# A change to a kernel

A Trainium2 kernel in raw Bass. Each change is traced through the code before it is run; then its result is given, and at the end why.

## The inputs

The reference program's inputs, by name, type and shape:

~~~text
L0_attn_hidden_states: float32 [8, 2048, 256]
L0_attn_w_q: float32 [256, 256]
L0_attn_w_k: float32 [256, 256]
L0_attn_w_v: float32 [256, 256]
L0_attn_w_o: float32 [256, 256]
L0_attn_gate: float32 [1]
L0_attn_memory: float32 [256, 256]
L0_attn_memory_norm: float32 [256]
L0_ffn_W_up: float32 [1024, 256]
L0_ffn_W_down: float32 [256, 1024]
L0_ffn_W_q: float32 [512, 256]
L0_ffn_keys: float32 [4, 64, 2, 64]
L0_ffn_down_embed: float32 [1024, 256]
L0_ffn_up_embed: float32 [1024, 256]
~~~

## The kernel

This version passes the check below. Parts that the changes do not touch are left out, as marked.

~~~python
import concourse.bass as bass
from concourse import mybir
from contextlib import ExitStack
def sandwich_kernel(nc, hidden, w_q, w_k, w_v, w_o, gate, memory, memory_norm,
                    W_up, W_down, W_rq, keys, down_embed, up_embed, out):
    fp32 = mybir.dt.float32
    fp32r = mybir.dt.float32r
    ALU = mybir.AluOpType
    ACT = mybir.ActivationFunctionType
    AX = mybir.AxisListType
    BATCH, SEQ, D = hidden.shape
    P = 128
    DC = D // P
    TILES = BATCH * SEQ // P
    CHUNKS = SEQ // P
    INNER = W_up.shape[0]
    IC = INNER // P
    HEADS, NKEYS, SIDES, KDIM = keys.shape
    GROUPS = SIDES * HEADS
    EXPERTS = down_embed.shape[0]
    EC = EXPERTS // P
    XIN = EXPERTS // NKEYS
    TOP = 8
    HALF = 512
    LAST_IN = EXPERTS - 1
    NEAR, WIDE = 2, 2
    FAR = TOP - NEAR
    NCAND = NEAR * TOP + FAR * WIDE
    LN_EPS = 1e-5
    EPS = 1e-6
    SLOTS = 4
# ... lines 32 to 34 left out
    with ctx:
        def sb(name, shape, dt=fp32):
            return ctx.enter_context(nc.sbuf_tensor(name, shape, dt))
        def sem(name):
            return ctx.enter_context(nc.semaphore(name))
        keys_in = sb("keys_in", [NKEYS, HEADS, SIDES, KDIM])
        row_in = sb("row_in", [1, 1 + D])
        HIGH, LOW = range(2)
        def halves(name, shape):
            return sb(name + "_high", shape, fp32r), sb(name + "_low", shape, fp32r)
        wqT, wkT, woT, memT = (sb(n, [P, DC, D]) for n in ("wqT", "wkT", "woT", "memT"))
        wvo = sb("wvo", [P, DC, D])
        mem_x = sb("mem_x", [P, DC, D + 1])
        wupT = sb("wupT", [P, DC, INNER])
        deT = halves("deT", [P, DC, EXPERTS])
        wdownT = sb("wdownT", [P, IC, D])
        ue = sb("ue", [P, EC, D])
        keysT = sb("keysT", [KDIM, GROUPS, NKEYS])
        route = halves("route", [P, DC, GROUPS * NKEYS])
        ident = sb("ident", [P, P])
# ... lines 55 to 61 left out
        x_mid = sb("x_mid", [P, SLOTS, D])
        x_out = sb("x_out", [P, D])
# ... lines 64 to 67 left out
        xn1, xn2, ln_o, ln_y, mix = (sb(n, [P, D]) for n in ("xn1", "xn2", "ln_o", "ln_y", "mix"))
        xn1T, xn2F = (sb(n, [P, DC, P]) for n in ("xn1T", "xn2F"))
        xn2T = halves("xn2T", [P, DC, P])
        eqk = sb("eqk", [P, 2 * DC, P])
        rqk = sb("rqk", [P, 2 * DC, P])
        sig = sb("sig", [P, 2 * DC, P])
        z_add = sb("z_add", [P, DC])
        v_one = sb("v_one", [P, D + 1])
        sk_nat = sb("sk_nat", [P, D])
        at = sb("at", [P, P])
# ... lines 78 to 80 left out
        state = sb("state", [P, BATCH, DC, D + 1])
        scores = sb("scores", [P, GROUPS, NKEYS])
        top = sb("top", [P, GROUPS, TOP])
        x_key = sb("x_key", [P, HEADS, TOP], mybir.dt.uint32)
        clamped = sb("clamped", [P, HEADS, NCAND])
        cand = sb("cand", [P, HEADS, NCAND])
        best = sb("best", [P, HEADS, TOP])
        neg_max = sb("neg_max", [P, HEADS])
        NC = HEADS * NCAND
        cdif = sb("cdif", [P, NC + HEADS * TOP])
# ... lines 91 to 99 left out
        wexp = sb("wexp", [P, HEADS, EXPERTS])
        y_sb = sb("y_sb", [P, D])
        hT = sb("hT", [P, IC, P])
        gT = sb("gT", [P, EC, P])
# ... lines 104 to 110 left out
        bank = [ctx.enter_context(nc.psum_tensor(f"bank{n}", [P, HALF], fp32)) for n in range(8)]
        t_ps = bank[0][:, 0:D]
        sk_ps = bank[0][:, D:2 * D]
        qk_ps = ds_ps = bank[1]
        y_ps = bank[2][:, 0:D]
        mem_ps = bank[3][:, 0:D + 1]
        at_ps = bank[3][:, HALF - P:HALF]
        v_ps = bank[4][:, 0:D]
        num_ps = bank[4][:, 0:D + 1]
        sc_ps = bank[5]
        d_ps = (bank[6], bank[7])
        g_ps = (bank[5], bank[6])
        u_ps = (bank[7], bank[5])
        s_w = sem("weights_in")
        s_const = sem("constants_ready")
        s_set_ps = sem("setup_in_psum")
# ... lines 127 to 131 left out
        s_stored = sem("x_stored")
# ... lines 133 to 147 left out
        (s_hT, s_wexp, s_wlast, s_wadd, s_pair, s_g_ps, s_gT, s_yh, s_y_ps, s_y, s_ln_y, s_out) = (
            sem(n) for n in (
                "hidden_halves_ready", "head_weights_ready", "last_expert_weight", "last_expert_added", "head_pairs_summed",
                "expert_weights_T_in_psum", "expert_weights_T_ready", "hidden_used", "y_in_psum", "y_ready",
                "y_normed", "x_out_ready"))
        LN_X, LN_O, LN_M, LN_Y = range(4)
# ... lines 154 to 157 left out
        def wait(eng, s, value):
            if not isinstance(value, int) or value > 0:
                eng.wait_ge(s, value)
        def alone(eng):
            eng.wait_ge(s_const, 1)
        STAGES = 5
        def pipeline(eng, body):
            def peeled(step):
                body(*(t if 0 <= t < TILES else None for t in range(step, step - STAGES, -1)))
            FIRST = STAGES
            for step in range(FIRST):
                peeled(step)
            with eng.Fori(FIRST, TILES) as i:
                body(i, i - 1, i - 2, i - 3, i - 4)
            for step in range(TILES, TILES + STAGES - 1):
                peeled(step)
        def slot(t):
            return t % SLOTS if isinstance(t, int) else t & (SLOTS - 1)
        def seq_of(t):
            return t % BATCH if isinstance(t, int) else t & (BATCH - 1)
        def chunk_of(t):
            return t // BATCH if isinstance(t, int) else (t >> (BATCH.bit_length() - 1)) & (CHUNKS - 1)
        def square_blocks(w):
            return [w[:, rc, dc * P:(dc + 1) * P] for dc in range(DC) for rc in range(DC)]
        def tall_blocks(w, dc, half):
            return [w[:, rc, dc * P:(dc + 1) * P] for rc in range(4 * half, 4 * half + 4)]
        def flat(wT):
            return wT[:, :, :].rearrange("p c n -> p (c n)")
# ... lines 186 to 190 left out
        for pair in range(IC // 2):
            turned.append(([wdown_in[:, dc, ic * P:(ic + 1) * P] for ic in (2 * pair, 2 * pair + 1) for dc in range(DC)],
                           wdownT[:, 2 * pair:2 * pair + 2, :].rearrange("p c n -> p (c n)"), None))
        TURNED = len(turned)
        SET_KEYS, SET_WVO, SET_MEM, SET_ROUTE, SET_GATE = TURNED, TURNED + 1, TURNED + 2, TURNED + 3, TURNED + 3 + DC
        SET_ALL = SET_GATE + 1
# ... lines 197 to 199 left out
        LOADS = 12
        block = ctx.enter_context(nc.Block())
        @block.sync
        def _(sp):
            for dst, src in ((wo_in, w_o), (mem_in, memory), (wq_in, w_q), (wk_in, w_k), (wv_in, w_v),
                             (wup_in, W_up), (de_in, down_embed), (wdown_in, W_down), (ue, up_embed)):
                sp.dma_start(dst[:, :, :], src.rearrange("(c p) n -> p c n", p=P)).then_inc(s_w, 16)
            sp.dma_start(wrq_in[:, :, :], W_rq.rearrange("(g n) d -> n g d", n=KDIM)).then_inc(s_w, 16)
            sp.dma_start(keys_in[:, :, :, :], keys.rearrange("h k s n -> k h s n")).then_inc(s_w, 16)
            sp.dma_start(row_in[:, 0:1], gate.rearrange("(a n) -> a n", a=1)).then_inc(s_w, 16)
            sp.dma_start(row_in[:, 1:1 + D], memory_norm.rearrange("(a n) -> a n", a=1)).then_inc(s_mem_x, 16)
            for dc in range(DC):
                sp.dma_start(mem_x[:, dc, D:D + 1],
                             memory_norm[dc * P:(dc + 1) * P].rearrange("(p a) -> p a", a=1)).then_inc(s_mem_x, 16)
            def load(t):
                wait(sp, s_xmid, t - SLOTS + 1)
                alone(sp)
                wait(sp, s_x, 16 * t)
                alone(sp)
                sp.dma_start(x_in[:, slot(t), :], x_tiles[:, chunk_of(t), seq_of(t), :]).then_inc(s_x, 16)
            def store(t):
                sp.wait_ge(s_out, t + 1)
                alone(sp)
                sp.dma_start(out_tiles[:, chunk_of(t), seq_of(t), :], x_out[:, :]).then_inc(s_stored, 16)
            for t in range(SLOTS):
                load(t)
            with sp.Fori(SLOTS, TILES) as i:
                load(i)
                store(i - SLOTS)
            for t in range(TILES - SLOTS, TILES):
                store(t)
            sp.wait_ge(s_stored, 16 * TILES)
        @block.gpsimd
        def _(pool):
            nc.gpsimd.memset(ident[:, :], 0.0).then_inc(s_const, 1)
            nc.gpsimd.memset(causal[:, :], 1.0).then_inc(s_const, 1)
            nc.gpsimd.memset(minus_half[:, :], -0.5).then_inc(s_const, 1)
            nc.gpsimd.memset(ln_eps[:, :], LN_EPS).then_inc(s_const, 1)
            nc.gpsimd.memset(ones_row[:, :], 1.0).then_inc(s_const, 1)
            nc.gpsimd.memset(v_one[:, D:D + 1], 1.0).then_inc(s_const, 1)
            for b in range(BATCH):
                nc.gpsimd.memset(state[:, b, :, :], 0.0).then_inc(s_state, 1)
            pool.wait_ge(s_const, 6)
            nc.gpsimd.affine_select(out=ident[:, :], in_=ident[:, :], compare_op=ALU.not_equal, fill=1.0, base=0,
                                    pattern=[[-1, P]], channel_multiplier=1).then_inc(s_const, 1)
            nc.gpsimd.affine_select(out=causal[:, :], in_=causal[:, :], compare_op=ALU.is_ge, fill=0.0, base=0,
                                    pattern=[[1, P]], channel_multiplier=-1).then_inc(s_const, 1)
            pool.wait_ge(s_const, 8)
            def inverse_std(n, t):
                pool.wait_ge(s_mv[n], t + 1)
                nc.gpsimd.tensor_tensor(var_eps[:, n:n + 1], mv[:, n, 1:2], ln_eps[:, :], ALU.add).then_inc(s_veps[n], 1)
                pool.wait_ge(s_veps[n], t + 1)
                nc.gpsimd.tensor_tensor(rstd[:, n:n + 1], var_eps[:, n:n + 1], minus_half[:, :], ALU.pow).then_inc(s_rstd[n], 1)
            def low_half(full, high_low, s_full, s_high, s_used, used, done, t):
                pool.wait_ge(s_full, t + 1)
                pool.wait_ge(s_high, t + 1)
                wait(pool, s_used, used)
                nc.gpsimd.tensor_tensor(flat(high_low[LOW]), flat(full), flat(high_low[HIGH]).bitcast(fp32),
                                        ALU.subtract).then_inc(done, 1)
            def body(n, a, f, g, h):
                if n is not None:
                    inverse_std(LN_X, n)
                if f is not None:
                    low_half(xn2F, xn2T, s_xn2F, s_xn2T, s_d_ps, 2 * f, s_xn2L, f)
                if h is not None:
                    inverse_std(LN_Y, h)
                if g is not None:
                    pool.wait_ge(s_wlast, g + 1)
                    pool.wait_ge(s_wexp, HEADS * g + 1)
                    nc.gpsimd.tensor_tensor(wexp[:, 0, LAST_IN:], wexp[:, 0, LAST_IN:], w_last[:, :], ALU.add).then_inc(s_wadd, 1)
                    pool.wait_ge(s_wadd, g + 1)
                    for k in range(0, HEADS, 2):
                        pool.wait_ge(s_wexp, HEADS * g + k + 2)
                        nc.gpsimd.tensor_tensor(wexp[:, k, :], wexp[:, k, :], wexp[:, k + 1, :], ALU.add).then_inc(s_pair, 1)
                if f is not None:
                    pool.wait_ge(s_sc, f + 1)
                    for k in range(HEADS):
                        wait(pool, s_sel, HEADS * f - HEADS + k + 1)
                        wait(pool, s_prob, HEADS * f - HEADS + k + 1)
                        nc.gpsimd.tensor_tensor(
                            sums[:, k, :, :],
                            scores[:, k, 0:XIN].unsqueeze(2).broadcast_to([P, XIN, NKEYS]),
                            scores[:, HEADS + k, :].unsqueeze(1).broadcast_to([P, XIN, NKEYS]),
                            ALU.add).then_inc(s_sum, 1)
                if a is not None:
                    inverse_std(LN_O, a)
                    inverse_std(LN_M, a)
            pipeline(pool, body)
        @block.tensor
        def _(pe):
# ... lines 290 to 292 left out
            def setup_bank(n):
                wait(pe, s_set_sb, n - 7)
                wait(pe, s_set_low, sum(k <= n - 8 for k in split_steps))
                return bank[n % 8]
# ... lines 297 to 323 left out
            nc.tensor.matmul(setup_bank(SET_GATE)[:, 0:1 + D], ones_row[:, :], row_in[:, :],
                             start=True, stop=True).then_inc(s_set_ps, 1)
            pe.wait_ge(s_set_sb, SET_ALL)
            pe.wait_ge(s_set_low, len(split))
            pe.wait_ge(s_gate, 6)
            def halves_product(out, lhs, rhs, low_ready):
                terms = [(HIGH, HIGH), (LOW, HIGH), (HIGH, LOW)]
                for k, (i, j) in enumerate(terms):
                    if k == 1:
                        low_ready()
                    for c in range(DC):
                        last = nc.tensor.matmul(out, lhs(i, c), rhs(j, c), start=(k == 0 and c == 0),
                                                stop=(k == 2 and c == DC - 1))
                return last
            def body(n, a, f, g, h):
                def low2():
                    pe.wait_ge(s_xn2L, f + 1)
                if f is not None:
# ... lines 342 to 345 left out
                    for c in range(DC):
                        last = nc.tensor.transpose(t_ps[:, c * P:(c + 1) * P], xn2[:, c * P:(c + 1) * P], ident[:, :])
                    last.then_inc(s_xn2T_ps, 1)
                if g is not None:
                    wait(pe, s_y, g)
                    pe.wait_ge(s_hT, 2 * g + 2)
                    for ic in range(IC):
                        last = nc.tensor.matmul(y_ps, hT[:, ic, :], wdownT[:, ic, :], start=(ic == 0), stop=False)
                    last.then_inc(s_yh, 1)
                if f is not None:
                    pe.wait_ge(s_xn2T, f + 1)
                    wait(pe, s_hT, 2 * f)
                    halves_product(sc_ps[:, :], lambda i, c: xn2T[i][:, c, :], lambda j, c: route[j][:, c, :],
                                   low2).then_inc(s_sc_ps, 1)
                    wait(pe, s_gT, 2 * f - 2)
                    for half in range(2):
                        halves_product(d_ps[half][:, :], lambda i, c: xn2T[i][:, c, :],
                                       lambda j, c: deT[j][:, c, half * HALF:(half + 1) * HALF],
                                       low2).then_inc(s_d_ps, 1)
                if a is not None:
                    pe.wait_ge(s_xn1T, a + 1)
                    wait(pe, s_sig, a)
# ... lines 368 to 377 left out
                    for c in range(DC):
                        last = nc.tensor.matmul(v_ps, xn1T[:, c, :], wvo[:, c, :], start=(c == 0), stop=(c == DC - 1))
                    last.then_inc(s_v_ps, 1)
                if g is not None:
                    pe.wait_ge(s_pair, HEADS // 2 * (g + 1))
                    wait(pe, s_gT, 2 * g)
                    for half in range(2):
                        if f is not None:
                            pe.wait_ge(*((s_sc, f + 1), (s_d, 2 * f + 1))[half])
                        for k in range(4):
                            e = 4 * half + k
                            for h in range(0, HEADS, 2):
                                last = nc.tensor.matmul(g_ps[half][:, k * P:(k + 1) * P], wexp[:, h, e * P:(e + 1) * P],
                                                        ident[:, :], is_transpose=True, start=(h == 0), stop=(h == HEADS - 2))
                        last.then_inc(s_g_ps, 1)
                if a is not None:
                    pe.wait_ge(s_sig, a + 1)
                    wait(pe, s_sk, a)
# ... lines 396 to 408 left out
                    pe.wait_ge(s_at, a + 1)
                    nc.tensor.matmul(num_ps, at[:, :], v_one[:, :], start=False, stop=True).then_inc(s_num_ps, 1)
                    for c in range(DC):
                        last = nc.tensor.matmul(mem_ps, sig[:, c, :], mem_x[:, c, :], start=(c == 0), stop=(c == DC - 1))
# ... lines 413 to 415 left out
                        last = nc.tensor.matmul(ds_ps[:, c * D:(c + 1) * D], sk_nat[:, c * P:(c + 1) * P], v_one[:, 0:D],
                                                start=True, stop=True)
                    last.then_inc(s_ds_ps, 1)
                if f is not None:
                    for half in range(2):
                        if half == 0:
                            pe.wait_ge(s_d, 2 * f + 2)
                        elif g is not None:
                            pe.wait_ge(s_gT, 2 * g + 1)
                        else:
                            pe.wait_ge(s_sc, f + 1)
                        pe.wait_ge(s_xn2F, f + 1)
                        for k in range(4):
                            ic = 4 * half + k
                            for c in range(DC):
                                last = nc.tensor.matmul(u_ps[half][:, k * P:(k + 1) * P], wupT[:, c, ic * P:(ic + 1) * P],
                                                        xn2F[:, c, :], start=(c == 0), stop=(c == DC - 1))
                        last.then_inc(s_u_ps, 1)
                if n is not None:
                    pe.wait_ge(s_xn1, n + 1)
                    if f is not None:
                        pe.wait_ge(s_xn2F, f + 1)
                    wait(pe, s_xn1T, n)
                    wait(pe, s_sk, n)
                    for c in range(DC):
                        last = nc.tensor.transpose(t_ps[:, c * P:(c + 1) * P], xn1[:, c * P:(c + 1) * P], ident[:, :])
                    last.then_inc(s_xn1T_ps, 1)
                if g is not None:
                    pe.wait_ge(s_gT, 2 * g + 2)
                    for e in range(EC):
                        last = nc.tensor.matmul(y_ps, gT[:, e, :], ue[:, e, :], start=False, stop=(e == EC - 1))
                    last.then_inc(s_y_ps, 1)
            pipeline(pe, body)
        @block.scalar
        def _(act):
            for n, (_, dst, _) in enumerate(turned):
                act.wait_ge(s_set_ps, n + 1)
                nc.scalar.copy(dst, bank[n % 8][:, :]).then_inc(s_set_sb, 1)
            act.wait_ge(s_set_ps, SET_KEYS + 1)
            nc.scalar.copy(keysT[:, :, :], bank[SET_KEYS % 8][0:KDIM, :].rearrange("p (g n) -> p g n", n=NKEYS)).then_inc(s_set_sb, 1)
            act.wait_ge(s_set_ps, SET_WVO + 1)
            nc.scalar.copy(flat(wvo), bank[SET_WVO % 8][:, :]).then_inc(s_set_sb, 1)
            act.wait_ge(s_set_ps, SET_MEM + 1)
            nc.scalar.copy(mem_x[:, :, 0:D], bank[SET_MEM % 8][:, :].rearrange("p (c n) -> p c n", n=D)).then_inc(s_set_sb, 1)
            for dc in range(DC):
                act.wait_ge(s_set_ps, SET_ROUTE + dc + 1)
                nc.scalar.copy(route[HIGH][:, dc, :], bank[(SET_ROUTE + dc) % 8][:, :]).then_inc(s_set_sb, 1)
            act.wait_ge(s_set_ps, SET_GATE + 1)
            nc.scalar.activation(gtmp[:, 0:1], bank[SET_GATE % 8][:, 0:1], ACT.Exp, scale=-1.0).then_inc(s_set_sb, 1)
            def body(n, a, f, g, h):
                def up_silu(half):
                    act.wait_ge(s_u_ps, 2 * f + 1 + half)
                    wait(act, s_yh, f)
                    nc.scalar.activation(hT[:, 4 * half:4 * half + 4, :].rearrange("p c n -> p (c n)"),
                                         u_ps[half][:, :], ACT.Silu).then_inc(s_hT, 1)
                def head_silu(t, h):
                    act.wait_ge(s_zexp, HEADS * t + h + 1)
                    wait(act, s_g_ps, 2 * t)
                    nc.scalar.activation(wexp[:, h, :], zexp[:, h, :], ACT.Silu).then_inc(s_wexp, 1)
                def down_copy(half):
                    act.wait_ge(s_d_ps, 2 * f + 1 + half)
                    wait(act, s_sel, HEADS * f)
                    wait(act, s_zlast, f)
                    nc.scalar.copy(down[:, half * HALF:(half + 1) * HALF], d_ps[half][:, :]).then_inc(s_d, 1)
                def gT_copy(half):
                    act.wait_ge(s_g_ps, 2 * g + 1 + half)
                    wait(act, s_y_ps, g)
                    nc.scalar.copy(gT[:, 4 * half:4 * half + 4, :].rearrange("p c n -> p (c n)"),
                                   g_ps[half][:, :]).then_inc(s_gT, 1)
                def head_prob(h):
                    act.wait_ge(s_sum, HEADS * f + h + 1)
                    act.wait_ge(s_negm, f + 1)
                    wait(act, s_zexp, HEADS * f - HEADS + h + 1)
                    nc.scalar.activation(prob[:, h, :], sums[:, h, :, :].rearrange("p x y -> p (x y)"), ACT.Exp,
                                         bias=neg_max[:, h:h + 1]).then_inc(s_prob, 1)
                if f is not None:
                    act.wait_ge(s_xn2T_ps, f + 1)
                    wait(act, s_u_ps, 2 * f)
                    wait(act, s_xn2L, f)
                    nc.scalar.copy(flat(xn2T[HIGH]), t_ps).then_inc(s_xn2T, 1)
                    nc.scalar.copy(flat(xn2F), t_ps).then_inc(s_xn2F, 1)
                if g is not None:
                    head_silu(g, 0)
                    head_silu(g, 1)
                    head_silu(g, 2)
                if g is not None:
                    head_silu(g, 3)
                if f is not None:
                    act.wait_ge(s_sc_ps, f + 1)
                    wait(act, s_sum, HEADS * f)
                    wait(act, s_xkey, f)
                    nc.scalar.copy(scores[:, :, :].rearrange("p g n -> p (g n)"), sc_ps[:, :]).then_inc(s_sc, 1)
                    down_copy(0)
                    down_copy(1)
                    act.wait_ge(s_cdif, 2 * f + 2)
                    nc.scalar.activation(cdif[:, :], cdif[:, :], ACT.Exp).then_inc(s_cexp, 1)
                    head_prob(0)
                if a is not None:
                    act.wait_ge(s_qk_ps, a + 1)
                    wait(act, s_sig, a)
                    nc.scalar.activation(eqk[:, :, :].rearrange("p c n -> p (c n)"), qk_ps[:, :], ACT.Exp).then_inc(s_eqk, 1)
                    nc.scalar.activation(rqk[:, :, :].rearrange("p c n -> p (c n)"), qk_ps[:, :], ACT.Relu).then_inc(s_rqk, 1)
                    act.wait_ge(s_v_ps, a + 1)
                    wait(act, s_ds_ps, a)
                    nc.scalar.copy(v_one[:, 0:D], v_ps).then_inc(s_v, 1)
                if f is not None:
                    head_prob(1)
                if g is not None:
                    gT_copy(0)
                if a is not None:
                    act.wait_ge(s_sk_ps, a + 1)
                    wait(act, s_ds_ps, a)
                    nc.scalar.copy(sk_nat[:, :], sk_ps).then_inc(s_sk, 1)
                if g is not None:
                    gT_copy(1)
                if f is not None:
                    head_prob(2)
                    head_prob(3)
                if n is not None:
                    act.wait_ge(s_xn1T_ps, n + 1)
                    wait(act, s_v_ps, n)
                    nc.scalar.copy(flat(xn1T), t_ps).then_inc(s_xn1T, 1)
                if f is not None:
                    up_silu(0)
                    up_silu(1)
                    act.wait_ge(s_zlast, f + 1)
                    wait(act, s_wadd, f)
                    nc.scalar.activation(z_last[:, :], z_last[:, :], ACT.Silu, accum_out=w_last[:, :]).then_inc(s_wlast, 1)
                if g is not None:
                    act.wait_ge(s_y_ps, g + 1)
                    wait(act, s_ln_y, g)
                    nc.scalar.copy(y_sb[:, :], y_ps).then_inc(s_y, 1)
            pipeline(act, body)
        @block.vector
        def _(dve):
            for k, (n, high, low) in enumerate(split):
                dve.wait_ge(s_set_sb, n + 1)
                nc.vector.tensor_tensor(low, bank[n % 8][:, :], high.bitcast(fp32), ALU.subtract).then_inc(s_set_low, 1)
            dve.wait_ge(s_set_sb, SET_ALL)
            nc.vector.reduce_sum(gtmp[:, 2:3], bank[SET_GATE % 8][:, 1:1 + D], axis=AX.X).then_inc(s_gate, 1)
            nc.vector.tensor_scalar(gtmp[:, 1:2], gtmp[:, 0:1], 1.0, None, ALU.add).then_inc(s_gate, 1)
            dve.wait_ge(s_gate, 2)
            nc.vector.reciprocal(gtmp[:, 0:1], gtmp[:, 1:2]).then_inc(s_gate, 1)
            nc.vector.tensor_scalar(gtmp[:, 3:4], gtmp[:, 2:3], EPS, None, ALU.is_ge).then_inc(s_gate, 1)
            dve.wait_ge(s_gate, 4)
            nc.vector.tensor_tensor(gates[:, 0:1], gtmp[:, 0:1], gtmp[:, 3:4], ALU.mult).then_inc(s_gate, 1)
            nc.vector.tensor_scalar(gates[:, 1:2], gtmp[:, 0:1], -1.0, 1.0, ALU.mult, ALU.add).then_inc(s_gate, 1)
            dve.wait_ge(s_gate, 6)
            dve.wait_ge(s_const, 8)
            def moments(n, src, t):
                wait(dve, s_mv[n], t)
                alone(dve)
                nc.vector.bn_stats(stats[:, n, :], src).then_inc(s_stats[n], 1)
                dve.wait_ge(s_stats[n], t + 1)
                alone(dve)
                nc.vector.bn_aggr(mv[:, n, :], stats[:, n, :]).then_inc(s_mv[n], 1)
            def normed(n, dst, src, t, done):
                dve.wait_ge(s_rstd[n], t + 1)
                nc.vector.tensor_scalar(dst, src, mv[:, n, 0:1], rstd[:, n:n + 1], ALU.subtract, ALU.mult).then_inc(done, 1)
            def per_head(x, width):
                return x.unsqueeze(2).broadcast_to([P, HEADS, width])
            def pairs(x, y):
                for a0, na, nb, at0 in ((0, NEAR, TOP, 0), (NEAR, FAR, WIDE, NEAR * TOP)):
                    yield (slice(at0, at0 + na * nb), nb,
                           x[:, :, a0:a0 + na].unsqueeze(3).broadcast_to([P, HEADS, na, nb]),
                           None if y is None else y[:, :, 0:nb].unsqueeze(2).broadcast_to([P, HEADS, na, nb]))
            def select(t, h):
                dve.wait_ge(s_sum, HEADS * t + h + 1)
                dve.wait_ge(s_d, 2 * t + 2)
                wait(dve, s_wexp, HEADS * t - HEADS + h + 1)
                nc.vector.scalar_tensor_tensor(zexp[:, h, :], sums[:, h, :, :].rearrange("p x y -> p (x y)"),
                                               best[:, h, TOP - 1:TOP], down[:, :],
                                               ALU.is_ge, ALU.mult).then_inc(s_sel, 1)
            def weigh(t, h):
                dve.wait_ge(s_sel, HEADS * t + h + 1)
                dve.wait_ge(s_prob, HEADS * t + h + 1)
                nc.vector.scalar_tensor_tensor(zexp[:, h, :], zexp[:, h, :], rz[:, h:h + 1], prob[:, h, :],
                                               ALU.mult, ALU.mult).then_inc(s_zexp, 1)
            def body(n, a, f, g, h):
# ... lines 595 to 597 left out
                    moments(LN_X, x_in[:, slot(n), :], n)
                if g is not None:
                    select(g, 3)
                if h is not None:
                    dve.wait_ge(s_y, h + 1)
                    wait(dve, s_ln_y, h)
                    moments(LN_Y, y_sb[:, :], h)
                if g is not None:
                    weigh(g, 2)
                if n is not None:
                    wait(dve, s_xn1T_ps, n)
                    normed(LN_X, xn1[:, :], x_in[:, slot(n), :], n, s_xn1)
                if h is not None:
                    wait(dve, s_out, h)
                    normed(LN_Y, ln_y[:, :], y_sb[:, :], h, s_ln_y)
                if g is not None:
                    weigh(g, 3)
                if h is not None:
                    dve.wait_ge(s_ln_y, h + 1)
                    wait(dve, s_stored, 16 * h)
                    nc.vector.tensor_tensor(x_out[:, :], x_mid[:, slot(h), :], ln_y[:, :], ALU.add).then_inc(s_out, 1)
                if f is not None:
                    dve.wait_ge(s_sc, f + 1)
                    wait(dve, s_cand, 2 * f)
                    alone(dve)
                    for n in range(GROUPS):
                        last = nc.vector.max(top[:, n, :], scores[:, n, :])
                    last.then_inc(s_top, 1)
                    dve.wait_ge(s_top, f + 1)
                    wait(dve, s_cm1, f)
                    for cols, nb, x, y in pairs(top[:, 0:HEADS, :], top[:, HEADS:, :]):
                        nc.vector.tensor_tensor(cand[:, :, cols].rearrange("p h (a b) -> p h a b", b=nb), x, y,
                                                ALU.add).then_inc(s_cand, 1)
                    wait(dve, s_clamped, 2 * f)
                    alone(dve)
                    for h in range(HEADS):
                        last = nc.vector.max_index(x_key[:, h, :], top[:, h, :], scores[:, h, :])
                    last.then_inc(s_xkey, 1)
                    dve.wait_ge(s_cand, 2 * f + 2)
                    wait(dve, s_sel, HEADS * f)
                    alone(dve)
                    for h in range(HEADS):
                        last = nc.vector.max(best[:, h, :], cand[:, h, :])
                    last.then_inc(s_best, 1)
                    dve.wait_ge(s_xkey, f + 1)
                    wait(dve, s_cm2, f)
# ... lines 644 to 647 left out
                    wait(dve, s_prob, HEADS * f)
                    nc.vector.tensor_scalar(neg_max[:, :], best[:, :, 0], -1.0, None, ALU.mult).then_inc(s_negm, 1)
                    wait(dve, s_pe, f)
                    wait(dve, s_zsum, f)
                    nc.vector.tensor_tensor(cdif[:, 0:NC].rearrange("p (h n) -> p h n", h=HEADS), cand[:, :, :],
                                            per_head(best[:, :, 0], NCAND), ALU.subtract).then_inc(s_cdif, 1)
                    nc.vector.tensor_tensor(cdif[:, NC:].rearrange("p (h n) -> p h n", h=HEADS), best[:, :, :],
                                            per_head(best[:, :, 0], TOP), ALU.subtract).then_inc(s_cdif, 1)
                    nc.vector.tensor_tensor(cmask[:, :, :], cand[:, :, :], per_head(best[:, :, TOP - 1], NCAND),
                                            ALU.is_ge).then_inc(s_cm1, 1)
# ... lines 658 to 660 left out
                    nc.vector.tensor_tensor(cmask[:, :, :], cmask[:, :, :], clamped[:, :, :], ALU.mult).then_inc(s_cm2, 1)
                    dve.wait_ge(s_cexp, f + 1)
                    wait(dve, s_rz, f)
                    nc.vector.reduce_sum(zsum[:, :], cdif[:, NC:].rearrange("p (h n) -> p h n", h=HEADS), axis=AX.X).then_inc(s_zsum, 1)
                    dve.wait_ge(s_cm2, f + 1)
                    nc.vector.tensor_tensor(cmask[:, :, :], cmask[:, :, :],
                                            cdif[:, 0:NC].rearrange("p (h n) -> p h n", h=HEADS), ALU.mult).then_inc(s_pe, 1)
                    dve.wait_ge(s_zsum, f + 1)
                    wait(dve, s_zexp, HEADS * f)
# ... lines 670 to 695 left out
                if a is not None:
                    dve.wait_ge(s_mem_ps, a + 1)
                    dve.wait_ge(s_num_ps, a + 1)
                    nc.vector.tensor_scalar(dens[:, 0:1], mem_ps[:, D:D + 1], EPS, None, ALU.max).then_inc(s_dens, 1)
                    nc.vector.tensor_scalar(dens[:, 1:2], num_ps[:, D:D + 1], EPS, None, ALU.max).then_inc(s_dens, 1)
                    dve.wait_ge(s_dens, 2 * a + 2)
                    nc.vector.reciprocal(rden[:, :], dens[:, :]).then_inc(s_rden, 1)
# ... lines 703 to 708 left out
                    nc.vector.scalar_tensor_tensor(mix[:, :], num_ps[:, 0:D], coef[:, 1:2], mix[:, :],
                                                   ALU.mult, ALU.add).then_inc(s_mix, 1)
                    dve.wait_ge(s_mix, a + 1)
                    moments(LN_O, mix[:, :], a)
                if f is not None:
                    weigh(f, 1)
                if a is not None:
                    wait(dve, s_xmid, a)
                    normed(LN_O, ln_o[:, :], mix[:, :], a, s_ln_o)
                    dve.wait_ge(s_ln_o, a + 1)
                    wait(dve, s_out, a - SLOTS + 1)
                    nc.vector.tensor_tensor(x_mid[:, slot(a), :], x_in[:, slot(a), :], ln_o[:, :], ALU.add).then_inc(s_xmid, 1)
                    dve.wait_ge(s_xmid, a + 1)
                    wait(dve, s_xn2, a)
                    moments(LN_M, x_mid[:, slot(a), :], a)
                    b = seq_of(a)
                    dve.wait_ge(s_ds_ps, a + 1)
                    dve.wait_ge(s_sig, a + 1)
                    dve.wait_ge(s_state, BATCH + a)
                    nc.vector.tensor_tensor(state[:, b, :, D:D + 1], state[:, b, :, D:D + 1], z_add[:, :].unsqueeze(2), ALU.add)
                    nc.vector.tensor_tensor(state[:, b, :, 0:D], state[:, b, :, 0:D],
                                            ds_ps[:, :].rearrange("p (c n) -> p c n", n=D), ALU.add).then_inc(s_state, 1)
                    wait(dve, s_xn2T_ps, a)
                    normed(LN_M, xn2[:, :], x_mid[:, slot(a), :], a, s_xn2)
            pipeline(dve, body)
_INS = ["L0_attn_hidden_states", "L0_attn_w_q", "L0_attn_w_k", "L0_attn_w_v", "L0_attn_w_o", "L0_attn_gate",
        "L0_attn_memory", "L0_attn_memory_norm", "L0_ffn_W_up", "L0_ffn_W_down", "L0_ffn_W_q", "L0_ffn_keys",
        "L0_ffn_down_embed", "L0_ffn_up_embed"]
def kernel(**inputs):
# ... lines 738 to 742 left out
    for name in _INS:
        a = _np.ascontiguousarray(inputs[name])
        arrays[f"in_{name}_dram"] = a
        args.append(nc.dram_tensor(f"in_{name}_dram", a.shape, mybir.dt.from_np(a.dtype), kind="ExternalInput").ap())
    shape = inputs["L0_attn_hidden_states"].shape
    args.append(nc.dram_tensor("out_0_dram", shape, mybir.dt.float32, kind="ExternalOutput").ap())
# ... lines 749 to 752 left out
~~~

## The check

Each version is built for the chip and then run in the instruction-level simulator with its race detector on. The run must end, and the outputs must be finite and agree with the reference within bounds. A version can fail by a data race, a semaphore race, a deadlock, NaN or inf, wrong values, a read of memory that it has not written, or a refusal by the build. The simulator fills memory that was never written with NaN and refuses most reads of bytes that still belong to an earlier tile. The race detector takes semaphore waits and drains, with what follows from them, as order. Queue order serves between TensorE's matmuls and transposes, except in the row-tile case below; on another engine it does not order a compute instruction's write after an earlier compute instruction's read, whatever the distance. It also counts as data races, when nothing orders them, two engines on one PSUM bank and 32-partition quadrant, reads included; two matmuls from different row tiles of one tiling mode into one bank and quadrant; and two Pool instructions in which different Q7 cores both read or both write the same 16 partitions, the cores being counted from each operand's start partition. A wait on an engine's compute instruction covers its earlier compute instructions. Most reads of SBUF or PSUM bytes last written under another tensor's name are refused, padding included.

## Change 1, to the kernel above

~~~diff
--- before.py
+++ after.py
@@ -119,8 +119,8 @@
         num_ps = bank[4][:, 0:D + 1]
         sc_ps = bank[5]
         d_ps = (bank[6], bank[7])
-        g_ps = (bank[5], bank[6])
-        u_ps = (bank[7], bank[5])
+        g_ps = (bank[6], bank[7])
+        u_ps = (bank[5], bank[6])
         s_w = sem("weights_in")
         s_const = sem("constants_ready")
         s_set_ps = sem("setup_in_psum")
@@ -257,20 +257,19 @@
                 nc.gpsimd.tensor_tensor(flat(high_low[LOW]), flat(full), flat(high_low[HIGH]).bitcast(fp32),
                                         ALU.subtract).then_inc(done, 1)
             def body(n, a, f, g, h):
+                def add_pair(k):
+                    pool.wait_ge(s_wexp, HEADS * g + 2 * k + 2)
+                    nc.gpsimd.tensor_tensor(wexp[:, 2 * k, :], wexp[:, 2 * k, :], wexp[:, 2 * k + 1, :], ALU.add).then_inc(s_pair, 1)
                 if n is not None:
                     inverse_std(LN_X, n)
                 if f is not None:
                     low_half(xn2F, xn2T, s_xn2F, s_xn2T, s_d_ps, 2 * f, s_xn2L, f)
-                if h is not None:
-                    inverse_std(LN_Y, h)
                 if g is not None:
                     pool.wait_ge(s_wlast, g + 1)
                     pool.wait_ge(s_wexp, HEADS * g + 1)
                     nc.gpsimd.tensor_tensor(wexp[:, 0, LAST_IN:], wexp[:, 0, LAST_IN:], w_last[:, :], ALU.add).then_inc(s_wadd, 1)
                     pool.wait_ge(s_wadd, g + 1)
-                    for k in range(0, HEADS, 2):
-                        pool.wait_ge(s_wexp, HEADS * g + k + 2)
-                        nc.gpsimd.tensor_tensor(wexp[:, k, :], wexp[:, k, :], wexp[:, k + 1, :], ALU.add).then_inc(s_pair, 1)
+                    add_pair(0)
                 if f is not None:
                     pool.wait_ge(s_sc, f + 1)
                     for k in range(HEADS):
@@ -281,8 +280,13 @@
                             scores[:, k, 0:XIN].unsqueeze(2).broadcast_to([P, XIN, NKEYS]),
                             scores[:, HEADS + k, :].unsqueeze(1).broadcast_to([P, XIN, NKEYS]),
                             ALU.add).then_inc(s_sum, 1)
+                if g is not None:
+                    add_pair(1)
                 if a is not None:
                     inverse_std(LN_O, a)
+                if h is not None:
+                    inverse_std(LN_Y, h)
+                if a is not None:
                     inverse_std(LN_M, a)
             pipeline(pool, body)
         @block.tensor
@@ -346,22 +350,6 @@
                     for c in range(DC):
                         last = nc.tensor.transpose(t_ps[:, c * P:(c + 1) * P], xn2[:, c * P:(c + 1) * P], ident[:, :])
                     last.then_inc(s_xn2T_ps, 1)
-                if g is not None:
-                    wait(pe, s_y, g)
-                    pe.wait_ge(s_hT, 2 * g + 2)
-                    for ic in range(IC):
-                        last = nc.tensor.matmul(y_ps, hT[:, ic, :], wdownT[:, ic, :], start=(ic == 0), stop=False)
-                    last.then_inc(s_yh, 1)
-                if f is not None:
-                    pe.wait_ge(s_xn2T, f + 1)
-                    wait(pe, s_hT, 2 * f)
-                    halves_product(sc_ps[:, :], lambda i, c: xn2T[i][:, c, :], lambda j, c: route[j][:, c, :],
-                                   low2).then_inc(s_sc_ps, 1)
-                    wait(pe, s_gT, 2 * f - 2)
-                    for half in range(2):
-                        halves_product(d_ps[half][:, :], lambda i, c: xn2T[i][:, c, :],
-                                       lambda j, c: deT[j][:, c, half * HALF:(half + 1) * HALF],
-                                       low2).then_inc(s_d_ps, 1)
                 if a is not None:
                     pe.wait_ge(s_xn1T, a + 1)
                     wait(pe, s_sig, a)
@@ -378,52 +366,82 @@
                     for c in range(DC):
                         last = nc.tensor.matmul(v_ps, xn1T[:, c, :], wvo[:, c, :], start=(c == 0), stop=(c == DC - 1))
                     last.then_inc(s_v_ps, 1)
+                if f is not None:
+                    pe.wait_ge(s_xn2T, f + 1)
+                    wait(pe, s_hT, 2 * f)
+                    halves_product(sc_ps[:, :], lambda i, c: xn2T[i][:, c, :], lambda j, c: route[j][:, c, :],
+                                   low2).then_inc(s_sc_ps, 1)
+                    wait(pe, s_gT, 2 * f - 2)
+                    for half in range(2):
+                        halves_product(d_ps[half][:, :], lambda i, c: xn2T[i][:, c, :],
+                                       lambda j, c: deT[j][:, c, half * HALF:(half + 1) * HALF],
+                                       low2).then_inc(s_d_ps, 1)
+                if h is not None:
+                    pe.wait_ge(s_gT, 2 * h + 2)
+                    for e in range(EC):
+                        last = nc.tensor.matmul(y_ps, gT[:, e, :], ue[:, e, :], start=False, stop=(e == EC - 1))
+                    last.then_inc(s_y_ps, 1)
+                if a is not None:
+                    pe.wait_ge(s_sig, a + 1)
+                    wait(pe, s_sk, a)
+                    for c in range(DC):
+                        last = nc.tensor.transpose(sk_ps[:, c * P:(c + 1) * P], sig[:, DC + c, :], ident[:, :])
+                    last.then_inc(s_sk_ps, 1)
+                    wait(pe, s_at, a)
+                    wait(pe, s_mix_mem, a)
+                    for c in range(DC):
+                        last = nc.tensor.matmul(at_ps, sig[:, DC + c, :], sig[:, c, :], start=(c == 0), stop=(c == DC - 1))
+                    last.then_inc(s_at_ps, 1)
+                    b = seq_of(a)
+                    pe.wait_ge(s_state, a + 1)
+                    pe.wait_ge(s_v, a + 1)
+                    for c in range(DC):
+                        nc.tensor.matmul(num_ps, sig[:, c, :], state[:, b, c, :], start=(c == 0), stop=False)
+                    pe.wait_ge(s_at, a + 1)
+                    nc.tensor.matmul(num_ps, at[:, :], v_one[:, :], start=False, stop=True).then_inc(s_num_ps, 1)
+                    for c in range(DC):
+                        last = nc.tensor.matmul(mem_ps, sig[:, c, :], mem_x[:, c, :], start=(c == 0), stop=(c == DC - 1))
+                    last.then_inc(s_mem_ps, 1)
+                    pe.wait_ge(s_sk, a + 1)
+                    for c in range(DC):
+                        last = nc.tensor.matmul(ds_ps[:, c * D:(c + 1) * D], sk_nat[:, c * P:(c + 1) * P], v_one[:, 0:D],
+                                                start=True, stop=True)
+                    last.then_inc(s_ds_ps, 1)
+                if g is not None:
+                    wait(pe, s_y, g)
+                    pe.wait_ge(s_hT, 2 * g + 2)
+                    for ic in range(IC):
+                        last = nc.tensor.matmul(y_ps, hT[:, ic, :], wdownT[:, ic, :], start=(ic == 0), stop=False)
+                    last.then_inc(s_yh, 1)
+                if n is not None:
+                    pe.wait_ge(s_xn1, n + 1)
+                    if f is not None:
+                        pe.wait_ge(s_xn2F, f + 1)
+                    wait(pe, s_xn1T, n)
+                    wait(pe, s_sk, n)
+                    for c in range(DC):
+                        last = nc.tensor.transpose(t_ps[:, c * P:(c + 1) * P], xn1[:, c * P:(c + 1) * P], ident[:, :])
+                    last.then_inc(s_xn1T_ps, 1)
                 if g is not None:
                     pe.wait_ge(s_pair, HEADS // 2 * (g + 1))
                     wait(pe, s_gT, 2 * g)
                     for half in range(2):
                         if f is not None:
-                            pe.wait_ge(*((s_sc, f + 1), (s_d, 2 * f + 1))[half])
+                            pe.wait_ge(s_d, 2 * f + 1 + half)
                         for k in range(4):
                             e = 4 * half + k
                             for h in range(0, HEADS, 2):
                                 last = nc.tensor.matmul(g_ps[half][:, k * P:(k + 1) * P], wexp[:, h, e * P:(e + 1) * P],
                                                         ident[:, :], is_transpose=True, start=(h == 0), stop=(h == HEADS - 2))
                         last.then_inc(s_g_ps, 1)
-                if a is not None:
-                    pe.wait_ge(s_sig, a + 1)
-                    wait(pe, s_sk, a)
-                    for c in range(DC):
-                        last = nc.tensor.transpose(sk_ps[:, c * P:(c + 1) * P], sig[:, DC + c, :], ident[:, :])
-                    last.then_inc(s_sk_ps, 1)
-                    wait(pe, s_at, a)
-                    wait(pe, s_mix_mem, a)
-                    for c in range(DC):
-                        last = nc.tensor.matmul(at_ps, sig[:, DC + c, :], sig[:, c, :], start=(c == 0), stop=(c == DC - 1))
-                    last.then_inc(s_at_ps, 1)
-                    b = seq_of(a)
-                    pe.wait_ge(s_state, a + 1)
-                    pe.wait_ge(s_v, a + 1)
-                    for c in range(DC):
-                        nc.tensor.matmul(num_ps, sig[:, c, :], state[:, b, c, :], start=(c == 0), stop=False)
-                    pe.wait_ge(s_at, a + 1)
-                    nc.tensor.matmul(num_ps, at[:, :], v_one[:, :], start=False, stop=True).then_inc(s_num_ps, 1)
-                    for c in range(DC):
-                        last = nc.tensor.matmul(mem_ps, sig[:, c, :], mem_x[:, c, :], start=(c == 0), stop=(c == DC - 1))
-                    last.then_inc(s_mem_ps, 1)
-                    pe.wait_ge(s_sk, a + 1)
-                    for c in range(DC):
-                        last = nc.tensor.matmul(ds_ps[:, c * D:(c + 1) * D], sk_nat[:, c * P:(c + 1) * P], v_one[:, 0:D],
-                                                start=True, stop=True)
-                    last.then_inc(s_ds_ps, 1)
                 if f is not None:
                     for half in range(2):
                         if half == 0:
-                            pe.wait_ge(s_d, 2 * f + 2)
+                            pe.wait_ge(s_sc, f + 1)
                         elif g is not None:
                             pe.wait_ge(s_gT, 2 * g + 1)
                         else:
-                            pe.wait_ge(s_sc, f + 1)
+                            pe.wait_ge(s_d, 2 * f + 1)
                         pe.wait_ge(s_xn2F, f + 1)
                         for k in range(4):
                             ic = 4 * half + k
@@ -431,20 +449,6 @@
                                 last = nc.tensor.matmul(u_ps[half][:, k * P:(k + 1) * P], wupT[:, c, ic * P:(ic + 1) * P],
                                                         xn2F[:, c, :], start=(c == 0), stop=(c == DC - 1))
                         last.then_inc(s_u_ps, 1)
-                if n is not None:
-                    pe.wait_ge(s_xn1, n + 1)
-                    if f is not None:
-                        pe.wait_ge(s_xn2F, f + 1)
-                    wait(pe, s_xn1T, n)
-                    wait(pe, s_sk, n)
-                    for c in range(DC):
-                        last = nc.tensor.transpose(t_ps[:, c * P:(c + 1) * P], xn1[:, c * P:(c + 1) * P], ident[:, :])
-                    last.then_inc(s_xn1T_ps, 1)
-                if g is not None:
-                    pe.wait_ge(s_gT, 2 * g + 2)
-                    for e in range(EC):
-                        last = nc.tensor.matmul(y_ps, gT[:, e, :], ue[:, e, :], start=False, stop=(e == EC - 1))
-                    last.then_inc(s_y_ps, 1)
             pipeline(pe, body)
         @block.scalar
         def _(act):
@@ -495,21 +499,13 @@
                     nc.scalar.copy(flat(xn2T[HIGH]), t_ps).then_inc(s_xn2T, 1)
                     nc.scalar.copy(flat(xn2F), t_ps).then_inc(s_xn2F, 1)
                 if g is not None:
-                    head_silu(g, 0)
-                    head_silu(g, 1)
-                    head_silu(g, 2)
-                if g is not None:
-                    head_silu(g, 3)
+                    for k in range(HEADS):
+                        head_silu(g, k)
                 if f is not None:
                     act.wait_ge(s_sc_ps, f + 1)
                     wait(act, s_sum, HEADS * f)
                     wait(act, s_xkey, f)
                     nc.scalar.copy(scores[:, :, :].rearrange("p g n -> p (g n)"), sc_ps[:, :]).then_inc(s_sc, 1)
-                    down_copy(0)
-                    down_copy(1)
-                    act.wait_ge(s_cdif, 2 * f + 2)
-                    nc.scalar.activation(cdif[:, :], cdif[:, :], ACT.Exp).then_inc(s_cexp, 1)
-                    head_prob(0)
                 if a is not None:
                     act.wait_ge(s_qk_ps, a + 1)
                     wait(act, s_sig, a)
@@ -519,32 +515,36 @@
                     wait(act, s_ds_ps, a)
                     nc.scalar.copy(v_one[:, 0:D], v_ps).then_inc(s_v, 1)
                 if f is not None:
-                    head_prob(1)
-                if g is not None:
-                    gT_copy(0)
+                    down_copy(0)
+                    down_copy(1)
+                    act.wait_ge(s_cdif, 2 * f + 2)
+                    nc.scalar.activation(cdif[:, :], cdif[:, :], ACT.Exp).then_inc(s_cexp, 1)
+                    head_prob(0)
+                if h is not None:
+                    act.wait_ge(s_y_ps, h + 1)
+                    wait(act, s_ln_y, h)
+                    nc.scalar.copy(y_sb[:, :], y_ps).then_inc(s_y, 1)
                 if a is not None:
                     act.wait_ge(s_sk_ps, a + 1)
                     wait(act, s_ds_ps, a)
                     nc.scalar.copy(sk_nat[:, :], sk_ps).then_inc(s_sk, 1)
-                if g is not None:
-                    gT_copy(1)
-                if f is not None:
+                if f is not None:
+                    head_prob(1)
                     head_prob(2)
                     head_prob(3)
                 if n is not None:
                     act.wait_ge(s_xn1T_ps, n + 1)
                     wait(act, s_v_ps, n)
                     nc.scalar.copy(flat(xn1T), t_ps).then_inc(s_xn1T, 1)
+                if g is not None:
+                    gT_copy(0)
+                    gT_copy(1)
                 if f is not None:
                     up_silu(0)
                     up_silu(1)
                     act.wait_ge(s_zlast, f + 1)
                     wait(act, s_wadd, f)
                     nc.scalar.activation(z_last[:, :], z_last[:, :], ACT.Silu, accum_out=w_last[:, :]).then_inc(s_wlast, 1)
-                if g is not None:
-                    act.wait_ge(s_y_ps, g + 1)
-                    wait(act, s_ln_y, g)
-                    nc.scalar.copy(y_sb[:, :], y_ps).then_inc(s_y, 1)
             pipeline(act, body)
         @block.vector
         def _(dve):
@@ -598,24 +598,13 @@
                     moments(LN_X, x_in[:, slot(n), :], n)
                 if g is not None:
                     select(g, 3)
-                if h is not None:
-                    dve.wait_ge(s_y, h + 1)
-                    wait(dve, s_ln_y, h)
-                    moments(LN_Y, y_sb[:, :], h)
                 if g is not None:
                     weigh(g, 2)
                 if n is not None:
                     wait(dve, s_xn1T_ps, n)
                     normed(LN_X, xn1[:, :], x_in[:, slot(n), :], n, s_xn1)
-                if h is not None:
-                    wait(dve, s_out, h)
-                    normed(LN_Y, ln_y[:, :], y_sb[:, :], h, s_ln_y)
                 if g is not None:
                     weigh(g, 3)
-                if h is not None:
-                    dve.wait_ge(s_ln_y, h + 1)
-                    wait(dve, s_stored, 16 * h)
-                    nc.vector.tensor_tensor(x_out[:, :], x_mid[:, slot(h), :], ln_y[:, :], ALU.add).then_inc(s_out, 1)
                 if f is not None:
                     dve.wait_ge(s_sc, f + 1)
                     wait(dve, s_cand, 2 * f)
@@ -710,6 +699,10 @@
                                                    ALU.mult, ALU.add).then_inc(s_mix, 1)
                     dve.wait_ge(s_mix, a + 1)
                     moments(LN_O, mix[:, :], a)
+                if h is not None:
+                    dve.wait_ge(s_y, h + 1)
+                    wait(dve, s_ln_y, h)
+                    moments(LN_Y, y_sb[:, :], h)
                 if f is not None:
                     weigh(f, 1)
                 if a is not None:
@@ -721,6 +714,10 @@
                     dve.wait_ge(s_xmid, a + 1)
                     wait(dve, s_xn2, a)
                     moments(LN_M, x_mid[:, slot(a), :], a)
+                if h is not None:
+                    wait(dve, s_out, h)
+                    normed(LN_Y, ln_y[:, :], y_sb[:, :], h, s_ln_y)
+                if a is not None:
                     b = seq_of(a)
                     dve.wait_ge(s_ds_ps, a + 1)
                     dve.wait_ge(s_sig, a + 1)
@@ -730,6 +727,10 @@
                                             ds_ps[:, :].rearrange("p (c n) -> p c n", n=D), ALU.add).then_inc(s_state, 1)
                     wait(dve, s_xn2T_ps, a)
                     normed(LN_M, xn2[:, :], x_mid[:, slot(a), :], a, s_xn2)
+                if h is not None:
+                    dve.wait_ge(s_ln_y, h + 1)
+                    wait(dve, s_stored, 16 * h)
+                    nc.vector.tensor_tensor(x_out[:, :], x_mid[:, slot(h), :], ln_y[:, :], ALU.add).then_inc(s_out, 1)
             pipeline(dve, body)
 _INS = ["L0_attn_hidden_states", "L0_attn_w_q", "L0_attn_w_k", "L0_attn_w_v", "L0_attn_w_o", "L0_attn_gate",
         "L0_attn_memory", "L0_attn_memory_norm", "L0_ffn_W_up", "L0_ffn_W_down", "L0_ffn_W_q", "L0_ffn_keys",
~~~

### Trace

1. Hunks in order.
 - Banks: `g_ps` becomes banks (6, 7) and `u_ps` becomes banks (5, 6); `sc_ps` stays on 5 and `d_ps` on 6, 7.
 - Pool body: the pair sums go through `add_pair`, pair 1 moves behind the `sums`, and `inverse_std(LN_Y, h)` moves between LN_O and LN_M.
 - TensorE body: qk and v come ahead of sc and d. The expert half of `y_ps` now runs one step later, for h, ahead of the sk block. The hidden half for g follows the ds block, then come the n transposes, the `g_ps` transposes and the u matmuls. The waits on `s_d` and `s_sc` are swapped to match the banks.
 - ScalarE body: eqk, rqk and the v copy come before the down copies; the `y_sb` copy is for h and precedes `sk_nat`; `head_prob(1)` follows `sk_nat`; the gT copies follow xn1T.
 - VectorE body: the three h blocks (moments LN_Y, normed LN_Y, `x_out`) move from before the f block to after it.

2. Bank 5. The `sc_ps` matmul follows `wait(pe, s_hT, 2 * f)`, so both u halves of tile f-1 have been read. `u_ps[0]` waits `s_sc, f + 1`, incremented by the scores copy, the printed reader of `sc_ps`. The bank is handed over by waits in both directions.

3. Banks 6 and 7. At step 5, f=3 and g=2.
 - d halves of tile 3 wait `s_hT` 6 (u[1] of tile 2 in bank 6 read) and `s_gT` 2·3-2=4 (g halves of tiles 0 and 1 copied).
 - `g_ps[0]` waits `s_d` 7 and `g_ps[1]` waits `s_d` 8, which are `down_copy(0)` and `down_copy(1)` of tile 3.
 - `u_ps[1]` in bank 6 waits `s_gT` 5, the copy of `g_ps[0]` of tile 2.
 - With g absent (step 2, f=0) it waits `s_d` 1.
 - With f absent (step TILES+2, g=TILES-1), bank 6 last held u[1] of tile g, and the hidden block has already waited `s_hT` 2g+2.
 No bank is open to a reader while it is rewritten.

4. Does the split accumulation in `y_ps` survive? The hidden half of tile g opens with `start=(ic == 0)`. One step later the same tile is h, and its expert half with `start=False` is issued before the next hidden half. Bank 2 holds only `y_ps` among the printed names. PSUM writes of matmuls land in issue order per the Trainium skill's PSUM page, so the group is contiguous in the bank. The next hidden half waits `s_y, g`, the copy of tile g-1, which is this step's h. `gT` is protected by `wait(act, s_y_ps, g)` and the expert half waits `s_gT` 2h+2. The accumulation holds.

5. Pool. `add_pair(0)` waits `s_wexp` 4g+2 and touches heads 0 and 1; `add_pair(1)` waits 4g+4 and touches heads 2 and 3. These give two `s_pair` increments per tile, and TensorE waits 2(g+1). With HEADS = 4 (`head_silu` covered heads 0 to 3) the counts agree. LN_O, LN_Y, LN_M on Pool is the order in which the VectorE text takes their moments, provided h is the right tile there.

6. ScalarE names. `head_silu(t, h)` and `head_prob(h)` have their own parameter h, and the new loop runs over k. So `if h is not None: act.wait_ge(s_y_ps, h + 1)` uses the body's h. It is a copy of `y_ps` into `y_sb` behind `wait(act, s_ln_y, h)`, so the earlier tile's readers are finished.

7. TensorE names. The `g_ps` block contains `for h in range(0, HEADS, 2):`, which rebinds the body's h to 2 at its end. Is h used after that? The expert block, `pe.wait_ge(s_gT, 2 * h + 2)`, stands earlier in the new text; only the u block follows, and it does not use h. Here the rebinding does no harm.

8. VectorE names. Does the same rebinding reach the moved blocks? The f block holds:
 `for n in range(GROUPS): last = nc.vector.max(top[:, n, :], scores[:, n, :])`
 `for h in range(HEADS): last = nc.vector.max_index(x_key[:, h, :], ...)`
 `for h in range(HEADS): last = nc.vector.max(best[:, h, :], cand[:, h, :])`
 These are Python loops in the function whose parameters are `n, a, f, g, h`, so they rebind the parameters. After them h is HEADS-1 = 3, whatever tile was passed, None included. Formerly all three h blocks preceded the loops. Now `dve.wait_ge(s_y, h + 1)` and everything after it follow them. The uses of n remain in front, so n is harmless.

9. Hand run of the prologue. `peeled(step)` passes (step, step-1, ..., step-4), None when negative.
 - Step 0: n=0, others None; f is None, h stays None.
 - Step 1: n=1, a=0; f None, h None.
 - Step 2: n=2, a=1, f=0, g None, h None. The f block runs and leaves h = 3. The a block reaches `moments(LN_O, ...)`. Then `if h is not None:` is true and VectorE issues `wait_ge(s_y, 4)`.
 Lines 670 to 695 are left out; they lie between the loops and the moved block. They would have to assign h anew to change this, and nothing printed suggests it; the surrounding calls `select(t, h)` and `weigh(t, h)` bind their h locally.

10. Can `s_y` reach 4 while VectorE stands there? The printed increment is the `y_sb` copy on ScalarE, once per tile under its own h. Its first one is for h=0 in step 4, and the fourth is for h=3 in step 7. Progress of the others:
 - ScalarE in step 2 runs `head_prob(1..3)` and goes on. For f=0, `up_silu` can finish.
 - Pool in step 2 has f=0 and a=1; `inverse_std(LN_O, 1)` can finish, as LN_O moments come before the wait. `inverse_std(LN_M, 1)` waits `s_mv[LN_M]` 2, which VectorE would increment only after the stuck wait. Pool stops there.
 - TensorE in step 3 has f=1 and waits for xn2 of tile 1 (its exact lines are left out), which comes from `normed(LN_M, xn2...)`, behind the stuck wait. The n=3 transposes also wait `s_xn1` 4, made by VectorE in step 3.
 - ScalarE in step 3 begins with `act.wait_ge(s_xn2T_ps, 2)` for f=1, which TensorE cannot supply.
 So `s_y` stays 0, and all four compute engines stop. VectorE waits for ScalarE's fourth y copy, which waits for TensorE, which waits for VectorE.

11. The loop trace for `Fori` would record the same constant 3 for h in `wait(dve, s_out, h)` and `slot(h)`, which would give wrong slots and semaphore values too, but execution does not get past step 2.

12. Weighing. Banks, accumulation, Pool counts and the ScalarE order close. The shadowed h on VectorE is certain on every schedule, since the wait on `s_y` 4 in step 2 has no producer that can run. No race is met ahead of it on the printed lines. The forecast is a hang.

Verdict before the run: it deadlocks (chance of passing: 3 in 100).

### Result

The version deadlocked.

~~~text
DeadlockException: Deadlock detected!
simulate(): machine quiescent with 9 timeline(s) still parked — deadlock:
  Core 0: PE waits for DVE, DVE waits for ACT, ACT waits for PE.
  The program has branches, so an instruction said to be still to come may never run.
  Core 0: PE is stuck at I-696 (EventSemaphore, just before kernel.py:351): xn2_ready (Sem133) is 1 and must be >= 2. DVE I-2133 (TensorScalarPtr, kernel.py:574) would add 1, but comes 21 instructions after I-2101, where DVE is stuck; 4 more instructions would add to it.
  Core 0: DVE is stuck at I-2101 (EventSemaphore, just before kernel.py:568): y_ready (Sem170) is 0 and must be >= 4. ACT I-1584 (TensorCopy, kernel.py:526) would add 1, but comes 67 instructions after I-1474, where ACT is stuck; 5 more instructions would add to it.
  Core 0: ACT is stuck at I-1474 (EventSemaphore, just before kernel.py:499): xn2T_in_psum (Sem134) is 1 and must be >= 2. PE I-698 (Matmult, kernel.py:351) would add 1, but comes 2 instructions after I-696, where PE is stuck; 4 more instructions would add to it.
  Core 0: SP is stuck at I-119 (EventSemaphore, just after kernel.py:219): x_out_ready (Sem172) is 0 and must be >= 1. DVE I-2136 (TensorTensor, kernel.py:733) would add 1, but comes 23 instructions after I-2101, where DVE is stuck; 7 more instructions would add to it.
  Core 0: PL 
~~~

## Trying a fix

Steps 8 to 10 found it. In the message DVE I-2101 needs `y_ready` (Sem170) at 4, which is `h + 1` with the rebound h = 3, while it is 0. Each loop needs its own name, including the harmless n loop and TensorE's step 7 loop. The message is cut at PL.

~~~diff
--- before.py
+++ after.py
@@ -431,7 +431,7 @@
                         for k in range(4):
                             e = 4 * half + k
-                            for h in range(0, HEADS, 2):
-                                last = nc.tensor.matmul(g_ps[half][:, k * P:(k + 1) * P], wexp[:, h, e * P:(e + 1) * P],
-                                                        ident[:, :], is_transpose=True, start=(h == 0), stop=(h == HEADS - 2))
+                            for head in range(0, HEADS, 2):
+                                last = nc.tensor.matmul(g_ps[half][:, k * P:(k + 1) * P], wexp[:, head, e * P:(e + 1) * P],
+                                                        ident[:, :], is_transpose=True, start=(head == 0), stop=(head == HEADS - 2))
                         last.then_inc(s_g_ps, 1)
                 if f is not None:
@@ -610,6 +610,6 @@
                     wait(dve, s_cand, 2 * f)
                     alone(dve)
-                    for n in range(GROUPS):
-                        last = nc.vector.max(top[:, n, :], scores[:, n, :])
+                    for group in range(GROUPS):
+                        last = nc.vector.max(top[:, group, :], scores[:, group, :])
                     last.then_inc(s_top, 1)
                     dve.wait_ge(s_top, f + 1)
@@ -620,12 +620,12 @@
                     wait(dve, s_clamped, 2 * f)
                     alone(dve)
-                    for h in range(HEADS):
-                        last = nc.vector.max_index(x_key[:, h, :], top[:, h, :], scores[:, h, :])
+                    for head in range(HEADS):
+                        last = nc.vector.max_index(x_key[:, head, :], top[:, head, :], scores[:, head, :])
                     last.then_inc(s_xkey, 1)
                     dve.wait_ge(s_cand, 2 * f + 2)
                     wait(dve, s_sel, HEADS * f)
                     alone(dve)
-                    for h in range(HEADS):
-                        last = nc.vector.max(best[:, h, :], cand[:, h, :])
+                    for head in range(HEADS):
+                        last = nc.vector.max(best[:, head, :], cand[:, head, :])
                     last.then_inc(s_best, 1)
                     dve.wait_ge(s_xkey, f + 1)
~~~

With the loops renamed, h stays None through step 3 and is the tile four behind n afterwards, so VectorE waits for the `y_sb` copy that ScalarE makes in the same step before `sk_nat`. The printed waits then form no cycle. The remaining risk is another rebinding of h in left-out lines, or a race in the new order that the deadlock hid. A pass is likelier than not. Chance of passing: 82 in 100.

The patched version passed the check.

The pass confirms that the four renamed loops cure the deadlock and that no left-out line rebinds h ahead of the moved blocks, which the forecast had left open. The patch adds no wait and keeps the whole change. The `for n in range(GROUPS):` and TensorE renames were not tested alone, and the printed lines need neither. The patched version was not run on a chip.

## Why change 1 failed

The rule comes from Python, the language in which the kernel is written: a loop variable rebinds a parameter of the same name for the rest of that function call. In the kernel before the change the same VectorE loops stood there, but all three printed `if h is not None:` blocks came before them, so the rebinding reached no printed use of h.

The debugging page of the Trainium skill lists unsatisfiable semaphore waits as a cause of hangs, so a chip would likely hang as well; not run.

The trace in hindsight. The forecast of a deadlock was right. Step 8 decided it by finding the rebound h, and steps 9 and 10 ran it to the wait that the message prints. Step 9 noted left-out lines that might have assigned h anew; the value 4 in the message shows that h is 3 after them, and the pass of the patched version, which renames only printed loops, shows that they do not rebind it. Step 10 relied on unseen lines for TensorE's wait on xn2; I-696 confirms it. Pool's stop is not confirmed, as its line is cut off. Step 11's wrong slots inside the loop were not reached by a run; the patched version does not have them, since h is no longer rebound there.

To carry over. When a block is moved within a Python function that builds instructions, check whether a loop it now follows rebinds a name the block uses, a parameter that may be None included.
